# A change to a kernel

A Trainium2 kernel in raw Bass. Each change is traced through the code before it is run; then its result is given, and at the end why.

## The inputs

From the reference program:

~~~python
kernel_name = 'mk_prb_d1_jaxref_r4_2f3741'
_drawn_inputs = setup_inputs
def setup_inputs(seed: int=0):
    np.random.seed(seed)
    _w = jnp.asarray
    def _L0_attn_setup():
        import jax, jax.numpy as jnp
        import numpy as np
        B, N, C, H = (8, 1024, 256, 16)
        D = C // H
        EPS = 1e-12
        def _l2norm(x):
            n = jnp.sqrt(jnp.sum(x * x, axis=-1, keepdims=True))
            return x / jnp.maximum(n, EPS)
        key = jax.random.key(seed)
        ks = jax.random.split(key, 5)
        return {'x': jax.random.normal(ks[0], (B, N, C), dtype=jnp.float32), 'qkv_w': jax.random.normal(ks[1], (C, 3 * C), dtype=jnp.float32) * 0.02, 'qkv_b': jax.random.normal(ks[2], (3 * C,), dtype=jnp.float32) * 0.02, 'proj_w': jax.random.normal(ks[3], (C, C), dtype=jnp.float32) * 0.02, 'proj_b': jax.random.normal(ks[4], (C,), dtype=jnp.float32) * 0.02}
    _L0_attn_in = _L0_attn_setup()
    def _L0_ffn_setup():
        import jax, jax.numpy as jnp
        import numpy as np
        HIDDEN = 256
        INTER = 1024
        key = jax.random.key(seed)
        k1, k2, k3, k4, k5 = jax.random.split(key, 5)
        hidden_states = jax.random.normal(k1, (4, 512, HIDDEN), dtype=jnp.float32)
        W1 = jax.random.normal(k2, (HIDDEN, INTER), dtype=jnp.float32) * (1.0 / np.sqrt(HIDDEN))
        b1 = jax.random.normal(k3, (INTER,), dtype=jnp.float32) * 0.02
        W2 = jax.random.normal(k4, (INTER, HIDDEN), dtype=jnp.float32) * (1.0 / np.sqrt(INTER))
        b2 = jax.random.normal(k5, (HIDDEN,), dtype=jnp.float32) * 0.02
        return {'hidden_states': hidden_states, 'W1': W1, 'b1': b1, 'W2': W2, 'b2': b2}
    _L0_ffn_in = _L0_ffn_setup()
    _d = {'L0_attn_x': _L0_attn_in['x'], 'L0_attn_qkv_w': _L0_attn_in['qkv_w'], 'L0_attn_qkv_b': _L0_attn_in['qkv_b'], 'L0_attn_proj_w': _L0_attn_in['proj_w'], 'L0_attn_proj_b': _L0_attn_in['proj_b'], 'L0_ffn_W1': _L0_ffn_in['W1'], 'L0_ffn_b1': _L0_ffn_in['b1'], 'L0_ffn_W2': _L0_ffn_in['W2'], 'L0_ffn_b2': _L0_ffn_in['b2']}
    _x0 = _d['L0_attn_x']
    _d['L0_attn_x'] = jax.random.normal(jax.random.fold_in(jax.random.key(seed), 1), (8, 1024, 256), dtype=_x0.dtype)
    del _x0
    return _d
def setup_inputs(seed=0):
    import zlib
    import numpy as np
    out = dict(_drawn_inputs(seed))
    spreads = {}
    factors = {'L0_attn_proj_b': 6.418, 'L0_ffn_b1': 8.0, 'L0_ffn_b2': 6.418}
    for name, (base, spread) in spreads.items():
        noise = np.random.default_rng([zlib.crc32(name.encode()), seed]).standard_normal(out[name].shape)
        drawn = base * np.exp(spread * noise) if base else spread * noise
        out[name] = jnp.asarray(drawn.astype(out[name].dtype))
    for name, factor in factors.items():
        out[name] = (out[name] * factor).astype(out[name].dtype)
    return out
~~~

## The kernel

This version passes the check below. Parts that the changes do not touch are left out, as marked.

~~~python
from contextlib import ExitStack
import numpy as np
import concourse.bass as bass
import concourse.mybir as mybir
F32, F32R = mybir.dt.float32, mybir.dt.float32r
ACT = mybir.ActivationFunctionType
ALU = mybir.AluOpType
AXIS = mybir.AxisListType
P = 128
BATCHES, TOKENS, C = 8, 1024, 256
HEADS = 16
D = C // HEADS
INTER = 1024
HALF = TOKENS // 2
TILES = HALF // P
PAIR = 2
PAIRS = TILES // PAIR
KC = C // P
JC = INTER // P
LN_EPS = 1e-5
NORM_EPS = 1e-12
RING = 4
PARTS = JC // 2
AHEAD = 2
BLOCK = 32
GROUPS = P // BLOCK
MOVES = GROUPS * GROUPS
def build(nc, x, qkv_w, qkv_b, proj_w, proj_b, w1, b1, w2, b2, out):
    x_halves = x.rearrange("b (u a p e) c -> (b u) p a (e c)", u=2, a=PAIRS, e=PAIR)
    x_tiles = x.rearrange("b (u t p) c -> (b u) p t c", u=2, t=TILES)
    out_tiles = out.rearrange("b (u t p) c -> (b u) p t c", u=2, t=TILES)
# ... lines 32 to 34 left out
    with ctx:
        def sb(name, shape, dtype=F32):
            return ctx.enter_context(nc.sbuf_tensor(name, shape, dtype))
        def bank(name):
            return ctx.enter_context(nc.psum_tensor(name, [P, 512], F32))
        def sem(name):
            return ctx.enter_context(nc.semaphore(name))
        w1_hi, w1_lo = (sb(f"w1_{n}", [P, KC, INTER], F32R) for n in ("hi", "lo"))
        w2_hi, w2_lo = (sb(f"w2_{n}", [P, JC, KC, P], F32R) for n in ("hi", "lo"))
        wqk_hi, wqk_lo = (sb(f"wqk_{n}", [P, KC, 2 * C], F32R) for n in ("hi", "lo"))
# ... lines 45 to 53 left out
        xn_hi, xn_lo = (sb(f"xn_{n}", [P, 2, TILES, C], F32R) for n in ("hi", "lo"))
        blocks = sb("blocks", [P, 2, GROUPS, KC, PAIRS, BLOCK, PAIR])
        x_blocks, q_blocks = blocks[:, 0], blocks[:, 1]
        xT_hi, xT_lo = (sb(f"xT_{n}", [P, 2, KC, HALF], F32R) for n in ("hi", "lo"))
        xT_raw = sb("xT_raw", [P, KC, HALF])
        h_hi, h_lo = (sb(f"h_{n}", [P, RING, HALF], F32R) for n in ("hi", "lo"))
# ... lines 60 to 105 left out
        pair_banks = [o_bank, [g_bank, w_bank[1]]]
        w1_sum = v_bank[0]
        w1_raise = [None, kv_bank[:, 0:2 * P], g_bank[:, 2 * P:4 * P], v_bank[1][:, 0:2 * P]]
        second_raise = xn_first[:, 0, :]
        g_banks = [g_bank, kv_bank]
        kv_raw = kv_bank[:].rearrange("p (g w n) -> p g w n", g=KC, w=2)
        x_loaded = [sem(f"x_loaded{u}") for u in range(2)]
        x_first_loaded = sem("x_first_loaded")
        y_loaded = [sem(f"y_loaded{u}") for u in range(2)]
        w1_loaded = [sem(f"w1_loaded{part}") for part in range(PARTS)]
        w2_loaded = [sem(f"w2_loaded{n}") for n in range(3)]
        wqk_loaded, wvp_loaded = sem("wqk_loaded"), sem("wvp_loaded")
        rows_loaded, bias_o_loaded, bias_T_loaded = sem("rows_loaded"), sem("bias_o_loaded"), sem("bias_T_loaded")
        stored = [sem(f"stored{u}") for u in range(2)]
        const_set, ln_eps_set = sem("const_set"), sem("ln_eps_set")
        bias_out_ready, bias_T_ready = sem("bias_out_ready"), sem("bias_T_ready")
        second_raise_copied, w1_second_raised = sem("second_raise_copied"), sem("w1_second_raised")
        w1_raise_ready, qkv_raise_ready = sem("w1_raise_ready"), sem("qkv_raise_ready")
        qkv_rows_loaded = sem("qkv_rows_loaded")
        signs_set, warm_set, raise_rows_cleared = sem("signs_set"), sem("warm_set"), sem("raise_rows_cleared")
        w1_summed, w1_raised, w1_hi_ready, w1_ready = (sem(f"w1_{n}") for n in ("summed", "raised", "hi_ready", "lo_ready"))
        wqk_raised, wqk_hi_ready, wqk_ready = (sem(f"wqk_{n}") for n in ("raised", "hi_ready", "lo_ready"))
        wv_raised = sem("wv_raised")
        w2_hi_ready, w2_ready = sem("w2_hi_ready"), sem("w2_ready")
        wvp_hi_ready, wvp_ready = sem("wvp_hi_ready"), sem("wvp_ready")
        ln_parts_done, ln_sums_done, ln_terms_done = (sem(f"ln_{n}_done") for n in ("parts", "sums", "terms"))
        ln_v_done, ln_y0_done, ln_e1_done, ln_e2_done, ln_rstd_done = (
            sem(f"ln_{n}_done") for n in ("v", "y0", "e1", "e2", "rstd"))
        ln_offset_done, xn_spread = sem("ln_offset_done"), sem("xn_spread")
        xn_done, xn_hi_done, xn_split_done = sem("xn_done"), sem("xn_hi_done"), sem("xn_split_done")
        xn_pair_spread = sem("xn_pair_spread")
        xT_pair_ready, xT_pair_hi_done, xT_pair_lo_done = (sem(f"xT_pair_{n}") for n in ("ready", "hi_done", "lo_done"))
        last_y_set = sem("last_y_set")
        x_transposed, x_moved, xT_ready = sem("x_transposed"), sem("x_moved"), sem("xT_ready")
        xT_hi_done, xT_lo_done = sem("xT_hi_done"), sem("xT_lo_done")
        qk_ready, qk_copied, qk_sq_done, qk_ss_done = (sem(f"qk_{n}") for n in ("ready", "copied", "sq_done", "ss_done"))
        qk_v_done, qk_y0_done, qk_e1_done, qk_e2_done, qk_rn_done = (
            sem(f"qk_{n}_done") for n in ("v", "y0", "e1", "e2", "rn"))
        k_done, q_done = sem("k_done"), sem("q_done")
        k_hi_done, k_lo_done = sem("k_hi_done"), sem("k_lo_done")
# ... lines 146 to 157 left out
        def wait(eng, semaphore, count):
            if not (isinstance(count, int) and count <= 0):
                eng.wait_ge(semaphore, count)
        def is_first(s):
            return isinstance(s, int) and s == 0
        def is_second(s):
            return isinstance(s, int) and s == 1
        def is_third(s):
            return isinstance(s, int) and s == 2
        def xn_of(s):
            return xn_first[:] if is_second(s) else y_sb[:, 0] if is_third(s) else xn[:]
        def by_tile(columns):
            return columns.rearrange("f (a p b) -> f a b p", a=PAIRS, b=PAIR)
        def in_pairs(columns):
            return columns.rearrange("f (a b p) -> f a b p", a=PAIRS, b=PAIR)
        def by_pair(tiles):
            return tiles.rearrange("p (a e) c -> p a (e c)", a=PAIRS)
        def by_block(rows):
            return rows.rearrange("p t c -> p (t c)").rearrange("p (f c) -> p f c", c=KC * BLOCK)
        def chunk_columns(j):
            return (slice(None), slice(None), slice(j * P, (j + 1) * P))
        def pair_tokens(a):
            return slice(a * PAIR * P, (a + 1) * PAIR * P)
        def part_columns(part):
            return (slice(None), slice(None), slice(part * 2 * P, (part + 1) * 2 * P))
        def by_chunk(columns):
            return columns.rearrange("p j (m k) -> p j k m", k=KC)
        def part_rows(part):
            return (slice(None), slice(part * 2, (part + 1) * 2))
        def all_batches(eng, opening, half, end, written_out=1):
            opening()
            half(0, 1, 1, False)
            end(0, False)
            with eng.Fori(1, BATCHES - written_out) as b:
                half(b, 2 * b, 0, False)
                half(b, 2 * b + 1, 1, False)
                end(b, False)
            for b in range(BATCHES - written_out, BATCHES):
                half(b, 2 * b, 0, b == BATCHES - 1)
                half(b, 2 * b + 1, 1, b == BATCHES - 1)
                end(b, b == BATCHES - 1)
        block = ctx.enter_context(nc.Block())
        @block.sync
        def _(sp):
# ... lines 202 to 215 left out
            def load_x(s, u):
                wait(sp, xn_spread if is_third(s) else xn_done, s - 1)
                if isinstance(s, int) and s == 2 * BATCHES - 1:
                    sp.dma_start(x_sb[:, u], x_tiles[s]).then_inc(x_loaded[u], 16)
                else:
                    sp.dma_start(by_pair(x_sb[:, u]), x_halves[s]).then_inc(x_loaded[u], 16)
            def load_y(b, u, last):
                wait(sp, stored[u], 16 * GROUPS * b)
                if last and u == 1:
                    sp.dma_start(y_sb[:, 1], x_tiles[2 * b + 1]).then_inc(y_loaded[1], 16)
                    return
                for q in range(GROUPS):
                    rows = slice(q * BLOCK, (q + 1) * BLOCK)
                    sp.dma_start(by_block(y_sb[rows, u]), x_blocked[2 * b + u][q]).then_inc(y_loaded[u], 16)
            def store_y(b, u):
                wait(sp, y_done, TILES * (2 * b + u + 1))
                for q in range(GROUPS):
                    rows = slice(q * BLOCK, (q + 1) * BLOCK)
                    sp.dma_start(out_blocked[2 * b + u][q], by_block(y_sb[rows, u])).then_inc(stored[u], 16)
            def move(blocks, to, moved):
                by_row = blocks.rearrange("p j k a c b -> p j (k a) (c b)")
                to_pairs = to.rearrange("f k (a n) -> f (k a) n", a=PAIRS)
                run = BLOCK * PAIR
                for g in range(GROUPS):
                    for j in range(GROUPS):
                        sp.dma_start(to_pairs[j * BLOCK:(j + 1) * BLOCK, :, g * run:(g + 1) * run],
                                     by_row[g * BLOCK:(g + 1) * BLOCK, j]).then_inc(moved, 16)
            def move_q(s, u):
                wait(sp, q_transposed, s + 1)
                if u == 0:
                    wait(sp, y_done, TILES * (s - 1))
                move(q_blocks, q_raw[u], q_moved)
            def move_x(s):
                wait(sp, x_transposed, s - 1)
                move(x_blocks, xT_raw[:], x_moved)
# ... lines 251 to 258 left out
            def opening():
                load_x(4, 0)
                move_x(2)
                move_q(0, 0)
# ... lines 263 to 277 left out
            def end(b, last):
                if not last:
                    return
                rows = out_tiles[2 * b + 1]
                sp.wait_ge(last_o_done, 1)
                sp.dma_start(rows[:, 0:2], y_sb[:, 1, 0:2, :]).then_inc(stored[1], 16)
                for t in range(2, TILES):
                    sp.wait_ge(last_o_done, t)
                    sp.dma_start(rows[:, t], y_sb[:, 1, t, :]).then_inc(stored[1], 16)
# ... lines 287 to 290 left out
        def _(pool):
            def split_xn(s, u):
                wait(pool, g_done, s - 1)
                wait(pool, xn_hi_done, s + 1)
                for t in range(TILES):
                    if t:
                        wait(pool, xn_split_done, TILES * s + t)
                    nc.gpsimd.tensor_tensor(xn_lo[:, u, t, :], xn_of(s)[:, t, :], xn_hi[:, u, t, :].bitcast(F32),
                                            ALU.subtract).then_inc(xn_split_done, 1)
            def add_last_bias(b):
                pool.wait_ge(y_loaded[1], 16 * (GROUPS * b + 1))
                nc.gpsimd.tensor_tensor(y_sb[:, 1], y_sb[:, 1],
                                        bias_out[:].unsqueeze(1).to_broadcast([P, TILES, C]),
                                        ALU.add).then_inc(last_y_set, 1)
            def add_rows(b, u):
                wait(pool, y_loaded[u], 16 * GROUPS * (b + 1))
                wait(pool, yT_spread, KC * (2 * b + u + 1))
                for t in range(TILES):
                    if t:
                        wait(pool, y_done, TILES * (2 * b + u) + t)
                    nc.gpsimd.tensor_tensor(y_sb[:, u, t, :], y_sb[:, u, t, :], y_rows[:, u, t, :],
                                            ALU.add).then_inc(y_done, 1)
            def w2_low(part):
                rows = part_rows(part)
                pool.wait_ge(w2_hi_ready, part + 1)
                nc.gpsimd.tensor_tensor(w2_lo[rows], by_chunk(w2_raw[rows]), w2_hi[rows].bitcast(F32),
                                        ALU.subtract).then_inc(w2_ready, 1)
            def less_first(cols):
                nc.gpsimd.tensor_tensor(qkv_raise[:, cols], qkv_raise[:, cols], qkv_first[:, cols],
                                        ALU.subtract).then_inc(qkv_raise_ready, 1)
# ... lines 321 to 344 left out
            def opening():
# ... lines 346 to 349 left out
                nc.gpsimd.tensor_tensor(w1_raw[second], w1_raw[second],
                                        second_raise.unsqueeze(1).to_broadcast([P, KC, 2 * P]), ALU.add).then_inc(w1_second_raised, 1)
                pool.wait_ge(w1_ready, 4)
                w2_low(0)
                pool.wait_ge(qkv_rows_loaded, 32)
# ... lines 355 to 382 left out
            def half(b, s, u, last):
                if not last:
                    split_xn(s + 2, u)
                elif u == 0:
                    pool.wait_ge(bias_out_ready, 1)
                    add_last_bias(b)
            def end(b, last):
                if not last:
                    add_rows(b, 0)
                    add_rows(b, 1)
            all_batches(pool, opening, half, end)
        @block.scalar
        def _(act):
            def copy(to, what):
                return nc.scalar.activation(to, what, ACT.Copy)
            def ln_root(s):
                if isinstance(s, int):
                    wait(act, ln_terms_done, s + 1)
                    wait(act, ln_sums_done, s + 1)
                    nc.scalar.activation(ln_y0[:], ln_moments[:, :, 1], ACT.Abs_reciprocal_sqrt, bias=ln_eps[:]).then_inc(ln_y0_done, 1)
                    return
                wait(act, ln_v_done, s + 1)
                nc.scalar.activation(ln_y0[:], ln_v[:], ACT.Abs_reciprocal_sqrt).then_inc(ln_y0_done, 1)
            def normalise(s, u):
                wait(act, ln_offset_done, s)
                if is_third(s):
                    act.wait_ge(w1_ready, JC)
                elif isinstance(s, int) and s == 3:
                    act.wait_ge(xT_ready, KC)
                    act.wait_ge(xn_split_done, TILES)
                elif not is_second(s):
                    wait(act, x_transposed, s - 2)
                    wait(act, xn_split_done, TILES * s)
# ... lines 416 to 422 left out
            def raise_first():
                act.wait_ge(xn_spread, 1)
                act.wait_ge(xT_pair_ready, KC)
                act.wait_ge(xT_ready, KC)
                nc.scalar.activation(xn[:, :, 0:1], xn[:, :, 0:1], ACT.Identity, bias=1.0).then_inc(xn_done, 1)
            def xn_high(s, u):
                wait(act, xn_done, s + 1)
                wait(act, g_done, s - 1)
                copy(xn_hi[:, u], xn_of(s)).then_inc(xn_hi_done, 1)
            def xT_high_pair(a, k):
                if a == 0:
                    act.wait_ge(xT_pair_ready, k + 1)
                else:
                    act.wait_ge(xT_ready, k + 1)
                to, transposed = xT_hi[:, 0, k, pair_tokens(a)], pair_banks[a][k][:, 0:PAIR * P]
                if k == 0:
                    done = nc.scalar.activation(to, transposed, ACT.Identity, bias=ident[:, 0:1])
                else:
                    done = copy(to, transposed)
                done.then_inc(xT_pair_hi_done if a == 0 else xT_hi_done, 1)
            def xT_high_first(s, u, k):
                wait(act, xT_ready, KC * s + k + 1)
                copy(xT_hi[:, u, k, :], first_banks[u][k][:]).then_inc(xT_hi_done, 1)
            def xT_high(s, u):
                wait(act, x_moved, 16 * MOVES * (s - 1))
                for k in range(KC):
                    copy(in_pairs(xT_hi[:, u, k, :]), by_tile(xT_raw[:, k, :])).then_inc(xT_hi_done, 1)
            def qk_out(s, u, t):
                wait(act, qk_ready, TILES * s + t + 1)
                wait(act, qk_ss_done, TILES * s + t - 1)
                nc.scalar.activation(qk_sq[:, t % 2, :], v_bank[t % 2][:], ACT.Square).then_inc(qk_sq_done, 1)
                if t == 0:
                    wait(act, q_transposed, s - 1)
                    wait(act, k_lo_done, s - 1)
                    if is_first(s):
                        act.wait_ge(wqk_ready, 1)
                    elif is_second(s):
                        act.wait_ge(w2_ready, PARTS)
                copy(qk[u][:, t, :], v_bank[t % 2][:]).then_inc(qk_copied, 1)
            def qk_root(s):
                wait(act, qk_v_done, s + 1)
                nc.scalar.activation(qk_y0[:], qk_v[:], ACT.Abs_reciprocal_sqrt).then_inc(qk_y0_done, 1)
            def k_high(s, u):
                wait(act, k_done, s + 1)
                wait(act, g_done, s)
                copy(k_hi, qk[u][:, :, C:2 * C]).then_inc(k_hi_done, 1)
            def h_high(s, j):
                wait(act, h_ready, JC * s + j + 1)
                nc.scalar.activation(h_hi[:, j % RING, :], w_bank[j % 2][:], ACT.Relu).then_inc(h_done, 1)
            def qT_high(s, u):
                wait(act, q_moved, 16 * MOVES * (s + 1))
                for k in range(KC):
                    copy(in_pairs(qT_hi[:, u, k, :]), by_tile(q_raw[u][:, k, :])).then_inc(qT_hi_done, 1)
            def yT_out(b, u, k):
                if u == 0:
                    wait(act, y_ready, KC * b + k + 1)
                else:
                    wait(act, o_ready, 2 * KC * b + KC + k + 1)
                wait(act, yT_spread, KC * (2 * b + u - 2) + k + 1)
                nc.scalar.activation(by_tile(yT[u][:, k, :]), in_pairs(o_bank[k][:]), ACT.Identity,
                                     bias=bias_T[:, k:k + 1]).then_inc(yT_copied, 1)
            def g_high(b):
                wait(act, g_done, 2 * b + 2)
                for k in range(KC):
                    copy(g_hi[:, k, :], g_banks[k][:, 0:C]).then_inc(g_hi_done, 1)
            def m_high(b):
                wait(act, m_ready, b + 1)
                copy(m_hi[:], by_chunk(g_bank[:].rearrange("p (g n) -> p g n", g=KC))).then_inc(m_hi_done, 1)
            def w1_high(part):
                cols = part_columns(part)
                if part == 0:
                    act.wait_ge(w1_summed, 1)
                    raised_part = w1_sum[:].rearrange("p (k n) -> p k n", k=KC)
                elif part == 1:
                    act.wait_ge(w1_second_raised, 1)
                    raised_part = w1_raw[cols]
                else:
                    act.wait_ge(w1_raised, part - 1)
                    raised_part = w1_raw[cols]
                copy(w1_hi[cols], raised_part).then_inc(w1_hi_ready, 1)
            def w2_high(part):
                rows = part_rows(part)
                act.wait_ge(w2_loaded[min(part, 2)], 16)
                copy(w2_hi[rows], by_chunk(w2_raw[rows])).then_inc(w2_hi_ready, 1)
            for row, of_w1 in enumerate((b1.rearrange("(o n) -> o n", o=1), w1[0:1, :])):
                act.dma_start(raise_rows[raise_row + row:raise_row + row + 1, :], of_w1).then_inc(rows_loaded, 16)
            act.wait_ge(const_set, 2)
            nc.scalar.activation(unread[:], positive[:], ACT.Abs_reciprocal_sqrt)
            act.wait_ge(ln_eps_set, 1)
            act.wait_ge(const_set, 4)
            ln_root(0)
            act.wait_ge(w1_raise_ready, 1)
            copy(second_raise, w1_raise[1]).then_inc(second_raise_copied, 1)
            w1_high(0)
            xT_high_pair(0, 0)
            xT_high_pair(0, 1)
            xT_high_pair(1, 0)
            xT_high_pair(1, 1)
            w1_high(1)
            w2_high(0)
            h_high(0, 0)
            raise_first()
            def opening():
                h_high(0, 1)
                h_high(0, 2)
                w1_high(2)
                w2_high(1)
                w1_high(3)
                h_high(0, 3)
                act.wait_ge(wqk_raised, 1)
                copy(wqk_hi[:], wqk_raw).then_inc(wqk_hi_ready, 1)
                h_high(0, 4)
                ln_root(1)
                qk_out(0, 0, 0)
                normalise(1, 1)
                qk_out(0, 0, 1)
                w2_high(2)
# ... lines 540 to 566 left out
            def half(b, s, u, last):
# ... lines 568 to 610 left out
                if ahead:
                    h_high(s + 1, 1)
                    if u == 0:
                        yT_out(b, 0, 0)
                        yT_out(b, 0, 1)
                else:
                    qT_high(s, u)
                if not last and not is_second(s):
# ... lines 619 to 634 left out
        def _(dve):
            def less(to, whole, high):
                return nc.vector.tensor_tensor(to, whole, high.bitcast(F32), ALU.subtract)
            def refine(s, v, y0, e, to, y0_done, e1_done, e2_done, to_done):
                wait(dve, y0_done, s + 1)
                nc.vector.tensor_tensor(e, v, y0, ALU.mult).then_inc(e1_done, 1)
                wait(dve, e1_done, s + 1)
                nc.vector.scalar_tensor_tensor(e, e, -0.5, y0, ALU.mult, ALU.mult).then_inc(e2_done, 1)
                wait(dve, e2_done, s + 1)
                nc.vector.scalar_tensor_tensor(to, e, 1.5, y0, ALU.add, ALU.mult).then_inc(to_done, 1)
                wait(dve, to_done, s + 1)
            def variance(s, b, u):
                row_stats(s, b, u)
                moments(s)
            def row_stats(s, b, u):
                first = is_first(s)
                if first:
                    wait(dve, x_first_loaded, 16)
                else:
                    wait(dve, x_loaded[u], 16 * (b + 1))
                for t in range(TILES):
                    if first and t == TILES // 2:
                        wait(dve, x_loaded[0], 16)
                    done = nc.vector.bn_stats(ln_parts[:, t, :], x_sb[:, u, t, :])
                done.then_inc(ln_parts_done, 1)
            def moments(s):
                wait(dve, ln_parts_done, s + 1)
                if isinstance(s, int):
                    for t in range(TILES):
                        done = nc.vector.bn_aggr(ln_moments[:, t, :], ln_parts[:, t, :])
                        if t >= TILES - 2:
                            done.then_inc(ln_terms_done if t < TILES - 1 else ln_sums_done, 1)
                    wait(dve, ln_terms_done, s + 1)
                    wait(dve, ln_sums_done, s + 1)
# ... lines 669 to 683 left out
            def spread(s):
                wait(dve, xn_spread if is_second(s) else xn_done, s)
                refine(s, ln_v[:], ln_y0[:], ln_e[:], ln_rstd[:],
                      ln_y0_done, ln_e1_done, ln_e2_done, ln_rstd_done)
                nc.vector.scalar_tensor_tensor(ln_offset[:], ln_mean, -1.0, ln_rstd[:], ALU.mult,
                                               ALU.mult).then_inc(ln_offset_done, 1)
            def normalise_first():
                refine(0, ln_v[:], ln_y0[:], ln_e[:], ln_rstd[:],
                      ln_y0_done, ln_e1_done, ln_e2_done, ln_rstd_done)
                for a in range(PAIRS):
                    for t in range(a * PAIR, (a + 1) * PAIR):
                        done = nc.vector.tensor_scalar(xn[:, t, :], x_sb[:, 0, t, :], ln_mean[:, t:t + 1],
                                                       ln_rstd[:, t:t + 1], ALU.subtract, ALU.mult)
                    done.then_inc(xn_pair_spread if a == 0 else xn_spread, 1)
            def raised(weights, by):
                return nc.vector.tensor_tensor(weights, weights, by.unsqueeze(1).to_broadcast(list(weights.shape)), ALU.add)
            def raise_w1(part):
                dve.wait_ge(w1_raise_ready, part)
                dve.wait_ge(w1_loaded[part], 16)
                raised(w1_raw[part_columns(part)], w1_raise[part]).then_inc(w1_raised, 1)
            def w1_low(part):
                cols = part_columns(part)
                dve.wait_ge(w1_hi_ready, part + 1)
                less(w1_lo[cols], w1_raw[cols], w1_hi[cols]).then_inc(w1_ready, 2)
            def w1_low_chunk(j):
                cols = chunk_columns(j)
                dve.wait_ge(w1_hi_ready, 1)
                less(w1_lo[cols], w1_sum[:].rearrange("p (k n) -> p k n", k=KC)[cols], w1_hi[cols]).then_inc(w1_ready, 1)
            def transpose_blocks(to, token_major, done):
                for a in range(PAIRS):
                    pair = token_major[:, a * PAIR:(a + 1) * PAIR, :].rearrange("p b (k j c) -> p b k j c", k=KC, c=BLOCK)
                    last = nc.vector.transpose(to[:, :, :, a].rearrange("p j k c b -> p b k j c"), pair)
                last.then_inc(done, 1)
            def transpose_x(s):
                wait(dve, xn_done, s + 1)
                wait(dve, x_moved, 16 * MOVES * (s - 2))
                transpose_blocks(x_blocks, xn_of(s), x_transposed)
            def transpose_q(s, u):
                wait(dve, q_done, s + 1)
                wait(dve, q_moved, 16 * MOVES * s)
                transpose_blocks(q_blocks, qk[u][:, :, 0:C], q_transposed)
            def xT_low_pair(a, k):
                dve.wait_ge(xT_pair_hi_done if a == 0 else xT_hi_done, k + 1)
                to, high = (t[:, 0, k, pair_tokens(a)] for t in (xT_lo, xT_hi))
                transposed = pair_banks[a][k][:, 0:PAIR * P]
                if k == 0:
                    done = nc.vector.scalar_tensor_tensor(to, transposed, ident[:, 0:1], high.bitcast(F32), ALU.add, ALU.subtract)
                else:
                    done = less(to, transposed, high)
                done.then_inc(xT_pair_lo_done if a == 0 else xT_lo_done, 1)
            def xT_low_first(s, u, k):
                wait(dve, xT_hi_done, KC * s + k + 1)
                less(xT_lo[:, u, k, :], first_banks[u][k][:], xT_hi[:, u, k, :]).then_inc(xT_lo_done, 1)
            def xT_low(s, u):
                for k in range(KC):
                    wait(dve, xT_hi_done, KC * s + k + 1)
                    less(in_pairs(xT_lo[:, u, k, :]), by_tile(xT_raw[:, k, :]), in_pairs(xT_hi[:, u, k, :])).then_inc(xT_lo_done, 1)
            def sum_squares(s, t):
                wait(dve, qk_sq_done, TILES * s + t + 1)
                nc.vector.tensor_reduce(qk_v[:, t, :], qk_sq[:, t % 2, :].rearrange("p (h d) -> p h d", d=D),
                                        AXIS.X, ALU.add).then_inc(qk_ss_done, 1)
            def bound(s):
                wait(dve, qk_ss_done, TILES * (s + 1))
                nc.vector.tensor_scalar(qk_v[:], qk_v[:], NORM_EPS * NORM_EPS, None, ALU.max).then_inc(qk_v_done, 1)
            def norms(s):
                wait(dve, qk_v_done, s + 1)
                refine(s, qk_v[:], qk_y0[:], qk_e[:], qk_rn[:],
                      qk_y0_done, qk_e1_done, qk_e2_done, qk_rn_done)
                wait(dve, qk_copied, TILES * (s + 1))
            def divide(n, u, done):
                part = qk[u][:, :, n * C:(n + 1) * C].rearrange("p t (h d) -> p t h d", d=D)
                by = qk_rn[:, :, n * HEADS:(n + 1) * HEADS].unsqueeze(3).to_broadcast([P, TILES, HEADS, D])
                nc.vector.tensor_tensor(part, part, by, ALU.mult).then_inc(done, 1)
            def k_low(s, u):
                wait(dve, k_hi_done, s + 1)
                less(k_lo, qk[u][:, :, C:2 * C], k_hi).then_inc(k_lo_done, 1)
            def qT_low(s, u):
                wait(dve, qT_hi_done, KC * (s + 1))
                to, high = (t[:, u].rearrange("f k (a b p) -> f (k a) b p", a=PAIRS, b=PAIR) for t in (qT_lo, qT_hi))
                less(to, q_raw[u].rearrange("f k (a p b) -> f (k a) b p", a=PAIRS, b=PAIR), high).then_inc(qT_lo_done, 1)
            def h_low(s, j):
                r = j % RING
                wait(dve, h_done, JC * s + j + 1)
                nc.vector.scalar_tensor_tensor(h_lo[:, r, :], w_bank[j % 2][:], 0.0, h_hi[:, r, :].bitcast(F32),
                                               ALU.max, ALU.subtract).then_inc(h_lo_done, 1)
            def g_low(b):
                for k in range(KC):
                    wait(dve, g_hi_done, KC * b + k + 1)
                    less(g_lo[:, k, :], g_banks[k][:, 0:C], g_hi[:, k, :]).then_inc(g_rest_done, 1)
                for k in range(KC):
                    wait(dve, g_rest_done, KC * b + k + 1)
                    nc.vector.tensor_tensor(g_lo[:, k, :], g_banks[k][:, C:2 * C], g_lo[:, k, :].bitcast(F32),
                                            ALU.add).then_inc(g_lo_done, 1)
            def mask_kv(b):
                wait(dve, kv_ready, b + 1)
                nc.vector.tensor_copy(kv[:], kv_raw[:, :, 0, :]).then_inc(kv_half_done, 1)
                wait(dve, kv_half_done, b + 1)
                nc.vector.tensor_tensor(kv[:], kv_raw[:, :, 1, :], kv[:], ALU.add).then_inc(kv_sum_done, 1)
                wait(dve, kv_sum_done, b + 1)
                nc.vector.tensor_tensor(kv[:], kv[:], head_mask[:], ALU.mult).then_inc(kv_masked, 1)
                wait(dve, kv_masked, b + 1)
                nc.vector.tensor_copy(kv_hi[:], kv[:]).then_inc(kv_hi_done, 1)
                wait(dve, kv_hi_done, b + 1)
                less(kv_lo[:], kv[:], kv_hi[:]).then_inc(kv_done, 1)
            def m_low(b):
                wait(dve, m_hi_done, b + 1)
                less(m_lo[:], by_chunk(g_bank[:].rearrange("p (g n) -> p g n", g=KC)), m_hi[:]).then_inc(m_lo_done, 1)
            def add_attention(b, k, last):
                wait(dve, o_ready, (2 * b * KC) + k + 1)
                wait(dve, yT_copied, KC * 2 * b + k + 1)
                to = by_tile(yT[0][:, k, :])
                nc.vector.tensor_tensor(to, in_pairs((last_banks if last else v_bank)[k][:]), to, ALU.add).then_inc(yT_added, 1)
            def spread_y(b, u, k):
                if u == 0:
                    wait(dve, yT_added, KC * b + k + 1)
                else:
                    wait(dve, yT_copied, KC * (2 * b + 1) + k + 1)
                if k == 0:
                    wait(dve, y_done, TILES * (2 * b + u - 1))
                rows = y_rows[:, u].rearrange("p t c -> p (t c)").rearrange("p (f c k) -> p k f c", c=BLOCK, k=KC)
                nc.vector.transpose(rows[:, k], yT[u][:, k, :].rearrange("p (f j) -> p f j", j=BLOCK)).then_inc(yT_spread, 1)
            def add_rows(b):
                dve.wait_ge(y_loaded[0], 16 * GROUPS * (b + 1))
                dve.wait_ge(yT_spread, KC * (2 * b + 1))
                nc.vector.tensor_tensor(y_sb[:, 0], y_sb[:, 0], y_rows[:, 0], ALU.add).then_inc(y_done, 1)
            def add_last(b):
                dve.wait_ge(last_y_set, 1)
                for n, (begin, stop, bank_of) in enumerate(((0, 2, o_bank[0]), (2, 3, o_bank[1]), (3, 4, v_bank[0]))):
                    dve.wait_ge(o_ready, 2 * KC * b + KC + n + 1)
                    tiles = y_sb[:, 1, begin:stop, :].rearrange("p t (m k) -> p t m k", k=KC)
                    by_channel = bank_of[:, 0:(stop - begin) * C].rearrange("p (t k m) -> p t m k", k=KC, m=P)
                    nc.vector.tensor_tensor(tiles, by_channel, tiles, ALU.add).then_inc(last_o_done, 1)
            nc.vector.memset(warm, 0.0).then_inc(warm_set, 1)
            nc.vector.memset(raise_rows[0:raise_row], 0.0).then_inc(raise_rows_cleared, 1)
            variance(0, 0, 0)
            normalise_first()
            dve.wait_ge(const_set, 4)
            xT_low_pair(0, 0)
            xT_low_pair(0, 1)
            w1_low_chunk(0)
            xT_low_pair(1, 0)
            xT_low_pair(1, 1)
            w1_low_chunk(1)
            w1_low(1)
            h_low(0, 0)
            def opening():
                h_low(0, 1)
                raise_w1(2)
                raise_w1(3)
                h_low(0, 2)
                w1_low(2)
                dve.wait_ge(qkv_raise_ready, 1)
                dve.wait_ge(wqk_loaded, 16)
                raised(wqk_raw, qkv_raise[:, 0:2 * C]).then_inc(wqk_raised, 1)
                h_low(0, 3)
                dve.wait_ge(wqk_hi_ready, 1)
                less(wqk_lo[:], wqk_raw, wqk_hi[:]).then_inc(wqk_ready, 1)
                row_stats(1, 0, 1)
# ... lines 842 to 877 left out
            def half(b, s, u, last):
# ... lines 879 to 909 left out
                if ahead:
                    sum_squares(s + 1, 1)
                else:
                    mask_kv(b)
                h_low(s, 6)
# ... lines 915 to 934 left out
                if ahead:
                    h_low(s + 1, 1)
                    divide(1, 1 - u, k_done)
                else:
                    qT_low(s, u)
            def end(b, last):
                if last:
                    for k in range(KC):
                        add_attention(b, k, last)
                        spread_y(b, 0, k)
                else:
                    for k in range(KC):
                        add_attention(b, k, last)
# ... lines 948 to 957 left out
        def _(pe):
            def product(to, left, right, first=True, last=True, shared=False):
                nc.tensor.matmul(to, left[0], right[0], start=first, stop=False, skip_group_check=shared)
                nc.tensor.matmul(to, left[0], right[1], start=False, stop=False, skip_group_check=shared)
                return nc.tensor.matmul(to, left[1], right[0], start=False, stop=last, skip_group_check=shared)
            def tile(t):
                return slice(t * P, (t + 1) * P)
            def raise_by(to, first):
                return nc.tensor.matmul(to, raise_signs[0:raise_row + 2], raise_rows[:, first:first + to.shape[1]], start=True, stop=True)
            def raise_first_part():
                sums = [w1_sum[:, k * 2 * P:(k + 1) * 2 * P] for k in range(KC)]
                for k in range(KC):
                    nc.tensor.matmul(sums[k], raise_signs[0:raise_row + 2], raise_rows[:, 0:2 * P],
                                     start=k == 0, stop=False, skip_group_check=True)
                raise_by(w1_raise[1], 2 * P).then_inc(w1_raise_ready, 1)
                pe.wait_ge(w1_loaded[0], 16)
                for k in range(KC):
                    done = nc.tensor.matmul(sums[k], ident[:], w1_raw[:, k, 0:2 * P],
                                            start=False, stop=k == KC - 1, skip_group_check=True)
                done.then_inc(w1_summed, 1)
            def transpose_pair(a):
                pe.wait_ge(xn_pair_spread if a == 0 else xn_spread, 1)
                for k in range(KC):
                    for e in range(PAIR):
                        done = nc.tensor.transpose(pair_banks[a][k][:, tile(e)], xn[:, a * PAIR + e, k * P:(k + 1) * P],
                                                   ident[:])
                    done.then_inc(xT_pair_ready if a == 0 else xT_ready, 1)
            def transpose_x(s, u):
                wait(pe, xn_done, s + 1)
                for k in range(KC):
                    for t in range(TILES):
                        done = nc.tensor.transpose(first_banks[u][k][:, tile(t)], xn_of(s)[:, t, k * P:(k + 1) * P],
                                                   ident[:])
                    done.then_inc(xT_ready, 1)
            def query_key(s, u, t, batch=0):
# ... lines 993 to 1000 left out
                for k in range(KC):
                    done = product(v_bank[t % 2][:],
                                   (xT_hi[:, u, k, tile(t)], xT_lo[:, u, k, tile(t)]),
                                   (wqk_hi[:, k, :], wqk_lo[:, k, :]), k == 0, k == KC - 1)
                done.then_inc(qk_ready, 1)
            def ffn_up(s, u, j):
                if is_first(s):
                    wait(pe, w1_ready, j + 1)
                wait(pe, h_lo_done, JC * s + j - 1)
                for k in range(KC):
                    done = product(w_bank[j % 2][:],
                                   (w1_hi[:, k, tile(j)], w1_lo[:, k, tile(j)]),
                                   (xT_hi[:, u, k, :], xT_lo[:, u, k, :]), k == 0, k == KC - 1)
                done.then_inc(h_ready, 1)
            def ffn_up_first():
                def part(k, a, weights, of, first=False, last=False):
                    return nc.tensor.matmul(w_bank[0][:, pair_tokens(a)], weights[:, k, tile(0)], of[:, 0, k, pair_tokens(a)],
                                            start=first, stop=last, skip_group_check=True)
                pe.wait_ge(w1_hi_ready, 1)
                for k in range(KC):
                    pe.wait_ge(xT_pair_hi_done, k + 1)
                    part(k, 0, w1_hi, xT_hi, first=k == 0)
                for k in range(KC):
                    pe.wait_ge(xT_pair_lo_done, k + 1)
                    part(k, 0, w1_hi, xT_lo)
                for k in range(KC):
                    pe.wait_ge(xT_hi_done, k + 1)
                    part(k, 1, w1_hi, xT_hi)
                pe.wait_ge(w1_ready, 1)
                for a in range(PAIRS):
                    for k in range(KC):
                        part(k, a, w1_lo, xT_hi)
                for k in range(KC):
                    pe.wait_ge(xT_lo_done, k + 1)
                    done = part(k, 1, w1_hi, xT_lo, last=k == KC - 1)
                done.then_inc(h_ready, 1)
            def chunks(columns):
                return columns.rearrange("p k m -> p (k m)")
            def ffn_down(s, batch, u, j, last=False):
                if is_first(s):
                    wait(pe, w2_ready, j // 2 + 1)
                wait(pe, h_lo_done, JC * s + j + 1)
                r = j % RING
                if last and u == 1:
                    ffn_down_last(s, batch, j)
                    return
                for k in range(KC):
                    if j == 0:
                        wait(pe, yT_copied, KC * (2 * batch + u - 1) + k + 1)
                    done = product(o_bank[k][:], (w2_hi[:, j, k, :], w2_lo[:, j, k, :]),
# ... lines 1051 to 1053 left out
            def ffn_down_last(s, batch, j):
                r = j % RING
                if j == 0:
                    wait(pe, qk_copied, TILES * (s + 1))
                for t in range(TILES):
                    if j == 0 and t % 2 == 0:
                        wait(pe, yT_copied, KC * 2 * batch + 1 + t // 2)
                    apart = t == TILES - 1
                    to = v_bank[0][:, 0:C] if apart else o_bank[t // 2][:, (t % 2) * C:(t % 2 + 1) * C]
                    product(to, (h_hi[:, r, tile(t)], h_lo[:, r, tile(t)]),
                            (chunks(w2_hi[:, j]), chunks(w2_lo[:, j])), j == 0 and (apart or t % 2 == 0), False, shared=True)
# ... lines 1065 to 1080 left out
            def key_value(b):
                wait(pe, g_lo_done, KC * (b + 1))
                wait(pe, kv_sum_done, b)
                for g in range(KC):
                    heads = slice(g * P, (g + 1) * P)
                    for k in range(KC):
                        nc.tensor.matmul(kv_raw[:, g, :, :], wv_hi[:, k, heads], g_parts[:, k, :, heads],
                                         start=g == 0 and k == 0, stop=False, skip_group_check=True)
                        done = nc.tensor.matmul(kv_raw[:, g, 0, :], wv_lo[:, k, heads], g_hi[:, k, heads],
                                                start=False, stop=g == KC - 1 and k == KC - 1, skip_group_check=True)
                done.then_inc(kv_ready, 1)
            def project(b):
                wait(pe, kv_done, b + 1)
                for g in range(KC):
                    done = product(g_bank[:, g * C:(g + 1) * C], (kv_hi[:, g, :], kv_lo[:, g, :]),
                                   (proj_hi[:, g, :], proj_lo[:, g, :]))
                done.then_inc(m_ready, 1)
            def attend(b, u, banks):
                wait(pe, m_lo_done, b + 1)
                wait(pe, qT_lo_done, 2 * b + u + 1)
                for k in range(KC):
                    for g in range(KC):
                        done = product(banks[k][:], (m_hi[:, g, k, :], m_lo[:, g, k, :]),
                                       (qT_hi[:, u, g, :], qT_lo[:, u, g, :]), g == 0 and u == 0, g == KC - 1,
                                       shared=u == 1)
                    done.then_inc(o_ready, 1)
            def attend_last(b):
                wait(pe, qT_lo_done, 2 * b + 2)
                for t in range(TILES):
                    to = v_bank[0][:, 0:C] if t == TILES - 1 else o_bank[t // 2][:, (t % 2) * C:(t % 2 + 1) * C]
                    for g in range(KC):
                        done = product(to, (qT_hi[:, 1, g, tile(t)], qT_lo[:, 1, g, tile(t)]),
                                       (chunks(m_hi[:, g]), chunks(m_lo[:, g])), False, g == KC - 1, shared=True)
                    if t:
                        done.then_inc(o_ready, 1)
            def keep_warm(count):
                for _ in range(count):
                    nc.tensor.matmul(w_bank[0][:, 0:P], warm, warm, start=True, stop=True)
# ... lines 1119 to 1131 left out
            def opening():
                for j in range(JC):
                    if j + AHEAD < JC:
                        ffn_up(0, 0, j + AHEAD)
                    else:
                        ffn_up(1, 1, j + AHEAD - JC)
                    ffn_down(0, 0, 0, j)
# ... lines 1139 to 1180 left out
            def end(b, last):
                if last:
                    attend_last(b)
                    return
                wait(pe, qk_copied, TILES * (2 * b + 3))
                attend(b, 0, v_bank)
                attend(b, 1, o_bank)
            all_batches(pe, opening, half, end)
INPUTS = {"L0_attn_x": "x", "L0_attn_qkv_w": "qkv_w", "L0_attn_qkv_b": "qkv_b", "L0_attn_proj_w": "proj_w",
          "L0_attn_proj_b": "proj_b", "L0_ffn_W1": "w1", "L0_ffn_b1": "b1", "L0_ffn_W2": "w2", "L0_ffn_b2": "b2"}
def kernel(**inputs):
    import concourse.bacc as bacc
    from concourse.bass_utils import run_bass_kernel_spmd
    nc = bacc.Bacc("TRN2", target_bir_lowering=False, num_devices=1)
    arrays, tensors = {}, {}
    for name, short in INPUTS.items():
        arrays[short] = np.ascontiguousarray(inputs[name])
        tensors[short] = nc.dram_tensor(short, arrays[short].shape, mybir.dt.from_np(arrays[short].dtype),
                                        kind="ExternalInput").ap()
    tensors["out"] = nc.dram_tensor("out", arrays["x"].shape, F32, kind="ExternalOutput").ap()
    build(nc, **tensors)
    return run_bass_kernel_spmd(nc, [arrays], core_ids=[0]).results[0]["out"]
~~~

## The check

Each version is built for the chip and then run in the instruction-level simulator with its race detector on. The run must end, and the outputs must be finite and agree with the reference within bounds. A version can fail by a data race, a semaphore race, a deadlock, NaN or inf, wrong values, a read of memory that it has not written, or a refusal by the build. The simulator fills memory that was never written with NaN and refuses most reads of bytes that still belong to an earlier tile. The race detector takes semaphore waits and drains, with what follows from them, as order. Queue order serves between TensorE's matmuls and transposes, except in the row-tile case below; on another engine it does not order a compute instruction's write after an earlier compute instruction's read, whatever the distance. It also counts as data races, when nothing orders them, two engines on one PSUM bank and 32-partition quadrant, reads included; two matmuls from different row tiles of one tiling mode into one bank and quadrant; and two Pool instructions in which different Q7 cores both read or both write the same 16 partitions, the cores being counted from each operand's start partition. A wait on an engine's compute instruction covers its earlier compute instructions. Most reads of SBUF or PSUM bytes last written under another tensor's name are refused, padding included.

## Change 1, to the kernel above

~~~diff
--- before.py
+++ after.py
@@ -124,6 +124,7 @@
         qkv_rows_loaded = sem("qkv_rows_loaded")
         signs_set, warm_set, raise_rows_cleared = sem("signs_set"), sem("warm_set"), sem("raise_rows_cleared")
         w1_summed, w1_raised, w1_hi_ready, w1_ready = (sem(f"w1_{n}") for n in ("summed", "raised", "hi_ready", "lo_ready"))
+        w1_first_hi_ready = sem("w1_first_hi_ready")
         wqk_raised, wqk_hi_ready, wqk_ready = (sem(f"wqk_{n}") for n in ("raised", "hi_ready", "lo_ready"))
         wv_raised = sem("wv_raised")
         w2_hi_ready, w2_ready = sem("w2_hi_ready"), sem("w2_ready")
@@ -490,16 +491,17 @@
                 copy(m_hi[:], by_chunk(g_bank[:].rearrange("p (g n) -> p g n", g=KC))).then_inc(m_hi_done, 1)
             def w1_high(part):
                 cols = part_columns(part)
-                if part == 0:
-                    act.wait_ge(w1_summed, 1)
-                    raised_part = w1_sum[:].rearrange("p (k n) -> p k n", k=KC)
-                elif part == 1:
+                if part == 1:
                     act.wait_ge(w1_second_raised, 1)
                     raised_part = w1_raw[cols]
                 else:
                     act.wait_ge(w1_raised, part - 1)
                     raised_part = w1_raw[cols]
                 copy(w1_hi[cols], raised_part).then_inc(w1_hi_ready, 1)
+            def w1_high_chunk(j, ready):
+                act.wait_ge(w1_summed, 1)
+                chunk = chunk_columns(j)
+                copy(w1_hi[chunk], w1_sum[:].rearrange("p (k n) -> p k n", k=KC)[chunk]).then_inc(ready, 1)
             def w2_high(part):
                 rows = part_rows(part)
                 act.wait_ge(w2_loaded[min(part, 2)], 16)
@@ -513,11 +515,12 @@
             ln_root(0)
             act.wait_ge(w1_raise_ready, 1)
             copy(second_raise, w1_raise[1]).then_inc(second_raise_copied, 1)
-            w1_high(0)
+            w1_high_chunk(0, w1_first_hi_ready)
             xT_high_pair(0, 0)
             xT_high_pair(0, 1)
             xT_high_pair(1, 0)
             xT_high_pair(1, 1)
+            w1_high_chunk(1, w1_hi_ready)
             w1_high(1)
             w2_high(0)
             h_high(0, 0)
@@ -707,7 +710,7 @@
                 less(w1_lo[cols], w1_raw[cols], w1_hi[cols]).then_inc(w1_ready, 2)
             def w1_low_chunk(j):
                 cols = chunk_columns(j)
-                dve.wait_ge(w1_hi_ready, 1)
+                dve.wait_ge(w1_first_hi_ready if j == 0 else w1_hi_ready, 1)
                 less(w1_lo[cols], w1_sum[:].rearrange("p (k n) -> p k n", k=KC)[cols], w1_hi[cols]).then_inc(w1_ready, 1)
             def transpose_blocks(to, token_major, done):
                 for a in range(PAIRS):
@@ -818,9 +821,9 @@
             variance(0, 0, 0)
             normalise_first()
             dve.wait_ge(const_set, 4)
+            w1_low_chunk(0)
             xT_low_pair(0, 0)
             xT_low_pair(0, 1)
-            w1_low_chunk(0)
             xT_low_pair(1, 0)
             xT_low_pair(1, 1)
             w1_low_chunk(1)
@@ -1016,20 +1019,21 @@
                 def part(k, a, weights, of, first=False, last=False):
                     return nc.tensor.matmul(w_bank[0][:, pair_tokens(a)], weights[:, k, tile(0)], of[:, 0, k, pair_tokens(a)],
                                             start=first, stop=last, skip_group_check=True)
-                pe.wait_ge(w1_hi_ready, 1)
+                pe.wait_ge(w1_first_hi_ready, 1)
                 for k in range(KC):
                     pe.wait_ge(xT_pair_hi_done, k + 1)
                     part(k, 0, w1_hi, xT_hi, first=k == 0)
+                pe.wait_ge(w1_ready, 1)
+                for k in range(KC):
+                    part(k, 0, w1_lo, xT_hi)
                 for k in range(KC):
                     pe.wait_ge(xT_pair_lo_done, k + 1)
                     part(k, 0, w1_hi, xT_lo)
                 for k in range(KC):
                     pe.wait_ge(xT_hi_done, k + 1)
                     part(k, 1, w1_hi, xT_hi)
-                pe.wait_ge(w1_ready, 1)
-                for a in range(PAIRS):
-                    for k in range(KC):
-                        part(k, a, w1_lo, xT_hi)
+                for k in range(KC):
+                    part(k, 1, w1_lo, xT_hi)
                 for k in range(KC):
                     pe.wait_ge(xT_lo_done, k + 1)
                     done = part(k, 1, w1_hi, xT_lo, last=k == KC - 1)
~~~

### Trace

1. Hunks in order.
- Hunk 1 adds one semaphore, `w1_first_hi_ready`.
- Hunk 2 removes the `part == 0` arm of `w1_high` and adds `w1_high_chunk(j, ready)`. This reads `w1_sum`, which is `v_bank[0]`, and writes 128 columns of `w1_hi` for each k.
- Hunk 3, ScalarE prologue: `w1_high(0)` becomes `w1_high_chunk(0, w1_first_hi_ready)`, and `w1_high_chunk(1, w1_hi_ready)` goes in after the four `xT_high_pair` calls.
- Hunk 4: `w1_low_chunk(0)` waits on the new semaphore, and `w1_low_chunk(1)` still waits on `w1_hi_ready`.
- Hunk 5: VectorE runs `w1_low_chunk(0)` before `xT_low_pair(0, 0)`.
- Hunk 6: `ffn_up_first` starts on `w1_first_hi_ready`, and its a = 0 `w1_lo` products move ahead of the `xT_lo` ones. Bank `w_bank[0]`.

2. Semaphore counts. `w1_first_hi_ready` gets one increment, from ScalarE, and its two waits ask for 1. `w1_hi_ready` gets 1 from `w1_high_chunk(1, ...)`, then 2 from `w1_high(1)`, 3 from part 2 and 4 from part 3. `w1_low(1)` waits for 2, and `w1_low(2)` for 3. These match the old counts. `w1_ready` goes 1, 2 by chunks and then 4 by `w1_low(1)`, all from VectorE, with the same producer order as before. No wait can be met by a different increment.

3. Shapes. `chunk_columns(j)` is `(:, :, j*128:(j+1)*128)`. `w1_sum[:]` viewed as "p k n" is [128, 2, 256], so the chunk is [128, 2, 128], and `w1_hi[chunk]` is [128, 2, 128] too. ScalarE may read PSUM and write SBUF. Chunks 0 and 1 together cover columns 0 to 255, as `part_columns(0)` did.

4. Is each half of `w1_hi` written before its reads? `ffn_up_first` uses `weights[:, k, tile(0)]`, columns 0 to 127, which chunk 0 writes; `pe.wait_ge(w1_first_hi_ready, 1)` covers them. The `w1_lo` products follow `pe.wait_ge(w1_ready, 1)`, which is `w1_low_chunk(0)` complete. For j = 1, `ffn_up` waits for `w1_ready` 2, which follows `w1_low_chunk(1)`, which waited for `w1_hi_ready` 1, so columns 128 to 255 of both halves are set. For j = 2 it waits for 3 and is met at 4. No read comes early.

5. Accumulation in `w_bank[0]`. Only `part(0, 0, w1_hi, xT_hi, first=True)` starts the group; it clears the bank's bits. The a = 1 columns then find clear bits at their first matmul, `part(0, 1, w1_hi, xT_hi)`, and overwrite. The trace of products per half is hi·hi, lo·hi, hi·lo for a = 0, and hi·hi, lo·hi, hi·lo for a = 1: three terms for two k each, as before. The `stop` is still on the last one. Sums are right, up to rounding.

6. Could the new order deadlock? VectorE's `w1_low_chunk(0)` needs ScalarE's chunk 0, which needs `w1_summed` from `raise_first_part`, which needs `w1_loaded[0]` and rows; none of these needs `xT_low`. ScalarE's `xT_high_pair` calls need transposes, which need `xn_pair_spread` and `xn_spread`, both given in `normalise_first` ahead of the VectorE wait. PE's new `w1_ready` wait needs only VectorE's chunk 0. The PE prologue calls fall in lines left out; but `transpose_pair(1)` has to precede `ffn_up_first`, since that function waits for `xT_hi_done`, which needs `xT_ready`. No cycle shows.

7. `v_bank[0]` has two reading engines: ScalarE in both `w1_high_chunk` calls and VectorE in both `w1_low_chunk` calls. All of them span 128 partitions of the one bank. The Trainium skill's PSUM page states that a ScalarE read against a VectorE read of the same bank and quadrant collides even at disjoint columns. So each ScalarE/VectorE pair needs an order.
- ScalarE chunk 0 against VectorE chunk 0: `dve.wait_ge(w1_first_hi_ready ...)` orders it.
- ScalarE chunk 0 against VectorE chunk 1: ordered through `w1_hi_ready`.
- ScalarE chunk 1 against VectorE chunk 1: `w1_hi_ready` orders it.
- ScalarE chunk 1 against VectorE chunk 0: does anything order this pair?

8. Follow that pair. VectorE chunk 0 is released as soon as ScalarE chunk 0 completes and signals only `w1_ready`. ScalarE chunk 1 has one wait, `act.wait_ge(w1_summed, 1)`, already met by chunk 0. Before it on ScalarE stand the four `xT_high_pair` calls, with waits `xT_pair_ready` 1, 2 and `xT_ready` 1, 2. Those come from PE transposes that wait for `xn_pair_spread` and `xn_spread`, and VectorE gives both in `normalise_first`, ahead of chunk 0. They therefore say nothing about chunk 0 having finished.

9. Is there an indirect path? The printed waits on `w1_ready` are PE's in `ffn_up_first` and `ffn_up`, Pool's `pool.wait_ge(w1_ready, 4)`, and ScalarE's in `normalise` for s = 2, later. PE's wait at 1 is inside `ffn_up_first`, which step 6 puts after `transpose_pair(1)`, so `xT_ready` 2 cannot carry it. `xT_pair_lo_done` and `xT_lo_done`, which would follow VectorE chunk 0 in its queue, are waited on by PE inside `ffn_up_first`, not by ScalarE before chunk 1. ScalarE's first wait downstream of that is `h_ready` in `h_high(0, 0)`, after chunk 1. No path is found.

10. Did the old code have the pair? There ScalarE read `w1_sum` once, in `w1_high(0)`, and both VectorE reads waited for `w1_hi_ready` 1. The second ScalarE read is new. The four ScalarE copies in between usually give VectorE time to finish, but elapsed time is not order for a detector that takes semaphore waits and drains.

11. Remaining places. `xT_low_pair` after the moved chunk still waits for its `xT_pair_hi_done` or `xT_hi_done`, so the `o_bank`, `g_bank` and `w_bank[1]` reads stay ordered per bank. The later rewrite of `v_bank[0]` is in `query_key`, whose waits are partly left out; ScalarE chunk 1 precedes VectorE chunk 1, so a wait on the latter covers it.

12. Weighing. Counts, sums and progress hold. The fault is the unordered ScalarE chunk 1 read against the VectorE chunk 0 read of `v_bank[0]`, a PSUM bank conflict in the prologue that exists on the printed waits whatever the timing. The forecast is a data race; what remains for a pass is an ordering wait in the omitted PE prologue.

Verdict before the run: it fails with a data race (chance of passing: 8 in 100).

### Result

The version failed with a data race.

~~~text
PsumBankConflict: PSUM bank conflict (core 0): Activation READ(v_bank0) and the earlier DVE READ(v_bank0) both use PSUM bank 2, partitions 0-31, and nothing orders them: the earlier instruction is DVE instruction #19 and engine Activation is only synchronized with DVE instructions through #18.
Prior Instruction I-1379 : DVE TensorTensor wait:S[w1_first_hi_ready]>=1 out=[dt.float32r@w1_lo_set:[[2048, 128], [1024, 2], [1, 128]]] in=[dt.float32@v_bank0_set:[[512, 128], [256, 2], [1, 128]], dt.float32@w1_hi_set:[[2048, 128], [1024, 2], [1, 128]]] op=AluOpType.subtract  update:S[w1_lo_ready]++1
Current Instruction I-834 : ACT Activation wait:S[w1_summed]>=1 out=[dt.float32r@w1_hi_set+128:[[2048, 128], [1024, 2], [1, 128]]] in=[dt.float32@v_bank0_set+128:[[512, 128], [256, 2], [1, 128]], 0, 1, 0] func=ActivationFunctionType.Copy  update:S[w1_hi_ready]++1
~~~

## Trying a fix

Steps 7 to 10 found this pair: Activation I-834 is `w1_high_chunk(1, w1_hi_ready)`, and DVE instruction #19, I-1379, is `w1_low_chunk(0)`. Both read `v_bank0`, bank 2; Activation knows DVE only through #18. The repair tried supplies a ScalarE wait for `w1_ready` 1 before chunk 1.

~~~diff
--- before.py
+++ after.py
@@ -501,4 +501,5 @@
             def w1_high_chunk(j, ready):
                 act.wait_ge(w1_summed, 1)
+                wait(act, w1_ready, j)
                 chunk = chunk_columns(j)
                 copy(w1_hi[chunk], w1_sum[:].rearrange("p (k n) -> p k n", k=KC)[chunk]).then_inc(ready, 1)
~~~

Count 1 of `w1_ready` comes only from `w1_low_chunk(0)`; count 2 needs `w1_hi_ready` from chunk 1, so it is ordered after the new wait. Chunk 0 skips the wait, and its VectorE reader needs only chunk 0, so no cycle arises. The remaining risk is a second fault in the left-out prologue, such as a later writer of `v_bank[0]` with too weak a wait; the unchanged counts make that unlikely. Chance of passing: 90 in 100.

The patched version passed the check.

The pass confirms that the wait orders ScalarE chunk 1 after VectorE chunk 0 and adds no deadlock or semaphore race; the patched version was not run on a chip. It cures the fault. It gives up the overlap of those two reads of `v_bank[0]`, which the bank rule forbids anyway, and holds the ScalarE instructions behind the wait until VectorE chunk 0 is done. It keeps the split and the reordered products. The printed code shows no other place to mend.

## Why change 1 failed

The deciding rule is in the message and on the Trainium skill's PSUM page: two engines on one bank and quadrant conflict, reads and disjoint columns included.

Before the change ScalarE read `w1_sum` once, in `w1_high(0)`, and both VectorE chunks waited for `w1_hi_ready` 1.

On a chip, reads that did overlap would raise `PSUM_COLLISION` and mostly return wrong data, by that page; whether they overlap here is not run.

The trace in hindsight. The forecast was right. Steps 7 to 9 decided it, and they hold. Step 6 inferred the place of `transpose_pair(1)` in the left-out PE prologue from the printed waits, and step 9 leaned on that; the message's "only synchronized with DVE instructions through #18" settles that no omitted wait ordered the pair. The pass of the patched version bears out, in the simulator, steps 2 to 6: counts, shapes, the regrouped `w_bank[0]` sums and the absence of a deadlock. The left-out `query_key` waits of step 11 gave no fault there either.

To carry over. When one engine's PSUM read is split so that another engine starts reading between the pieces, check that each later piece is ordered against the other engine's reads wherever the two share a bank and a 32-partition quadrant, even where both only read and their columns differ.
